# A change to a kernel

A Trainium2 kernel in Tile. Each change is traced through the code before it is run; then its result is given, and at the end why.

## The inputs

The reference program's inputs, by name, type and shape:

~~~text
x: float32 [64, 32, 256]
itok_B_1_198: int32 [64]
itok_B_0_7: int32 [64]
itok_B_0_6: int32 [64]
itok_B_0_15: int32 [64]
L0_cond_weights: float32 [200, 32, 32]
L0_attn_Wq: float32 [2048, 256]
L0_attn_Wk: float32 [2048, 256]
L0_attn_Wv: float32 [2048, 256]
L0_attn_Wg: float32 [2048, 256]
L0_attn_Wo: float32 [256, 2048]
L0_attn_Ws1: float32 [16, 256]
L0_attn_Ws2: float32 [1024, 16]
L0_attn_bs2: float32 [1024]
L0_attn_g_norm_weight: float32 [128]
L0_cond2_Wg: float32 [256, 1024]
L0_cond2_Wu: float32 [256, 1024]
L0_cond2_Wd: float32 [1024, 256]
L0_cond2_Ag: float32 [8, 256, 16]
L0_cond2_Bg: float32 [8, 16, 1024]
L0_cond2_Au: float32 [8, 256, 16]
L0_cond2_Bu: float32 [8, 16, 1024]
L0_cond2_Ad: float32 [8, 1024, 16]
L0_cond2_Bd: float32 [8, 16, 256]
L0_ffn_w1: float32 [682, 256]
L0_ffn_w3: float32 [682, 256]
L0_ffn_w2: float32 [256, 682]
L1_cond_W: float32 [256, 256]
L1_cond_A: float32 [8, 16, 256]
L1_cond_Bm: float32 [8, 256, 16]
L1_cond_scalings: float32 [8]
L1_attn_W_qkv: float32 [256, 768]
L1_attn_b_qkv: float32 [768]
L1_attn_W_dense: float32 [256, 256]
L1_attn_b_dense: float32 [256]
L1_cond2_W: float32 [16, 256, 256]
L1_cond2_b: float32 [16, 256]
L1_ffn_w_gate_up: float32 [1408, 256]
L1_ffn_w_down: float32 [256, 704]
~~~

## The kernel

This version passes the check below. Parts that the changes do not touch are left out, as marked.

~~~python
from contextlib import ExitStack
import numpy as np
import concourse.bass as bass
import concourse.tile as tile
from concourse import mybir
from concourse._compat import with_exitstack
F32 = mybir.dt.float32
I32 = mybir.dt.int32
AF = mybir.ActivationFunctionType
ALU = mybir.AluOpType
AX = mybir.AxisListType
P = 128
B = 64
T = 32
D = 256
NG = 16
# ... lines 17 to 34 left out
    same = p[:, None] // T == p[None, :] // T
# ... lines 36 to 69 left out
):
    nc = tc.nc
    MULT, ADD, SUB, MAX, MIN = ALU.mult, ALU.add, ALU.subtract, ALU.max, ALU.min
    keep = ctx.enter_context(tc.tile_pool(name="keep", bufs=1))
    psum = ctx.enter_context(tc.tile_pool(name="psum", bufs=8, space=bass.MemoryType.PSUM))
    def bank():
        return psum.tile([P, 512], F32, tag="ps", name="ps")
# ... lines 77 to 80 left out
    def const(name):
        lo, hi = _CONST[name]
        return ct[:, lo:hi]
    ident = const("ident")
    xq = []
    for q in range(8):
        t = keep.tile([P, 2, D], F32, tag=f"x{q}", name=f"x{q}")
# ... lines 88 to 90 left out
        xq.append(t)
    xg = [xq[g // 2][:, g % 2, :] for g in range(NG)]
# ... lines 93 to 102 left out
    def idx(name, of=itf):
        lo, hi = _IDX[name]
        return of[:, lo:hi]
    cidx = keep.tile([P, NG], I32, tag="cidx", name="cidx")
    nc.vector.tensor_scalar(cidx, idx("cond_tok"), 32.0, const("p_mod32"), MULT, ADD)
    eidx = keep.tile([P, B], I32, tag="eidx", name="eidx")
    nc.vector.tensor_scalar(eidx, idx("expert"), 128.0, const("p"), MULT, ADD)
    m7 = keep.tile([P, B], F32, tag="m7", name="m7")
    nc.vector.tensor_scalar(m7, idx("lora"), const("adapter"), None, ALU.is_equal)
    m6 = keep.tile([P, B], F32, tag="m6", name="m6")
    nc.vector.tensor_scalar(m6, idx("lora2"), const("adapter"), scal, ALU.is_equal, MULT)
    slots = ctx.enter_context(tc.tile_pool(name="slots", bufs=10))
    def slot(name, shape):
        return slots.tile(shape, F32, tag="slot", name=name)
    kept = ctx.enter_context(tc.tile_pool(name="kept", bufs=1))
    f1 = kept.tile([P, 2, 768], F32, tag="f1", name="f1")
    f3 = kept.tile([P, 2, 768], F32, tag="f3", name="f3")
    f2w = kept.tile([P, 6, D], F32, tag="f2w", name="f2w")
    f13 = kept.tile([P, 2, P], F32, tag="f13", name="f13")
    guT = kept.tile([P, 2, 1408], F32, tag="guT", name="guT")
    dnT = kept.tile([P, 6, D], F32, tag="dnT", name="dnT")
    def largest(s, r, v):
        nc.vector.tensor_reduce(s, v, AX.X, MAX, apply_absolute_value=True)
        nc.vector.tensor_scalar(s, s, 1.0 / 127.0, 1e-8, MULT, MAX)
        nc.vector.reciprocal(r, s)
    def rounded(v, s, r):
        nc.vector.tensor_scalar(v, v, r, ROUND, MULT, ADD)
        nc.vector.tensor_scalar(v, v, ROUND, 127.0, SUB, MIN)
        nc.vector.tensor_scalar(v, v, -127.0, s, MAX, MULT)
    def prepare(pool):
        for t, src in ((f1, f1T), (f3, f3T), (f2w, f2T)):
            nc.scalar.dma_start(out=t, in_=src.rearrange("(c p) f -> p c f", p=P))
        nc.gpsimd.memset(dnT[:64, 5, :], 0.0)
        rows = [(wgu[k * P : (k + 1) * P, :], D) for k in range(11)]
        rows += [(wdown[k * P : (k + 1) * P, :], 704) for k in range(2)]
        tiles = {}
# ... lines 139 to 145 stand in the diff
            flat = t.rearrange("p c f -> p (c f)")
            part = pool.tile([P, 1], F32, tag="part", name="part")
            yield
            nc.vector.tensor_reduce(part, flat, AX.X, ADD, apply_absolute_value=True)
            yield
            ps = bank()
            nc.tensor.matmul(ps[:, :1], lhsT=ones, rhs=part, start=True, stop=True)
            s = pool.tile([P, 1], F32, tag="tsc", name="tsc")
            nc.vector.tensor_scalar(s, ps[:, :1], 1.0 / (682 * 256), None, MULT)
            r = pool.tile([P, 1], F32, tag="trc", name="trc")
            nc.vector.reciprocal(r, s)
            for lo in (0, 768):
                v = flat[:, lo : lo + 768]
                yield
                nc.vector.tensor_scalar(v, v, r, ROUND, MULT, ADD)
                nc.vector.tensor_scalar(v, v, ROUND, 1.0, SUB, MIN)
                yield
                nc.vector.tensor_scalar(v, v, -1.0, s, MAX, MULT)
        for i, t in enumerate((f1, f3)):
            nc.gpsimd.tensor_copy(f13[:, :, i * 64 : (i + 1) * 64], t[:, :, 640:704])
        load_row(0)
        load_row(1)
        for k, (_, n) in enumerate(rows):
# ... lines 169 to 171 left out
            yield
            largest(s, r, t)
            rounded(t, s, r)
            yield
            if k < 11:
                ps = bank()
                for c in range(2):
                    nc.tensor.transpose(ps[:, c * P : (c + 1) * P], t[:, c * P : (c + 1) * P], ident)
                nc.scalar.copy(
                    guT[:, :, k * P : (k + 1) * P], ps[:, :D].rearrange("p (c f) -> p c f", c=2)
                )
            else:
                cols = slice((k - 11) * P, (k - 10) * P)
                ps, p5 = bank(), bank()
                for c in range(4):
                    nc.tensor.transpose(ps[:, c * P : (c + 1) * P], t[:, c * P : (c + 1) * P], ident)
                nc.tensor.transpose(p5[:, :P], t[:, 512:640], ident)
                nc.tensor.transpose(p5[:, P : 2 * P], t[:, 576:704], ident)
# ... lines 190 to 196 stand in the diff
        preparing = prepare(s1.enter_context(tc.tile_pool(name="rows", bufs=2)))
        weights = {}
        def load_weights(hq):
            got = []
            for name, src in (("wq", wqT), ("wk", wkT), ("wv", wvT), ("wg", wgT)):
                t = slot(name, [P, 2, 512])
                cols = slice(hq * 512, (hq + 1) * 512)
                if name in ("wv", "wg"):
                    nc.sync.dma_start(out=t, in_=src[:, cols].rearrange("(c p) f -> p c f", p=P))
                else:
                    for c in range(2):
                        halves = src[c * P : (c + 1) * P, cols].rearrange(
                            "p (h half r) -> p half h r", h=4, half=2
                        )
                        for half in range(2):
                            nc.sync.dma_start(
                                out=t[:, c, half * 256 : (half + 1) * 256].rearrange(
                                    "p (h r) -> p h r", h=4
                                ),
                                in_=halves[:, half, :, :],
                            )
                got.append(t)
            t = slot("wo", [P, 4, D])
# ... lines 220 to 223 left out
        def scale_wo(hq):
            t = weights[hq][4]
            nc.vector.tensor_scalar(t, t, gnwt, None, MULT)
        ws1c = p1.tile([P, 2, 16], F32, tag="ws1c", name="ws1c")
        nc.sync.dma_start(out=ws1c, in_=ws1T.rearrange("(c p) r -> p c r", p=P))
        ws1 = p1.tile([P, 2, 4, 32], F32, tag="ws1", name="ws1")
        nc.vector.memset(ws1, 0.0)
        for i in range(4):
            nc.vector.tensor_copy(ws1[:, :, i, :16], ws1c)
        ws2 = p1.tile([P, 1024], F32, tag="ws2", name="ws2")
        for i in range(4):
            nc.sync.dma_start(out=ws2[32 * i : 32 * i + 17, :], in_=ws2T)
# ... lines 236 to 249 stand in the diff
                w4 = work.tile([P, 4, T], F32, tag="w4", name="w4")
                nc.vector.tensor_tensor(
                    w4,
                    cwt[:, g, :].unsqueeze(1).to_broadcast([P, 4, T]),
                    const("blk4").unsqueeze(2).to_broadcast([P, 4, T]),
                    MULT,
                )
                for c in range(2):
                    nc.tensor.matmul(
                        banks[c][:, gi * P : (gi + 1) * P],
                        lhsT=xg[g][:, c * P : (c + 1) * P],
                        rhs=w4.rearrange("p a b -> p (a b)"),
# ... lines 262 to 280 stand in the diff
        state = [{} for _ in steps]
        def at(i):
            hq, q = steps[i]
            return hq, q, weights[hq], hsT[q // 2], (q % 2) * 256, state[i]
        def project_qk(i, which, pr):
            hq, q, w, hs, lo, s = at(i)
            wt = w[0 if which == "q" else 1]
            ps = bank()
            for half in range(2):
                for c in range(2):
                    nc.tensor.matmul(
                        ps[:, half * 256 : (half + 1) * 256],
                        lhsT=wt[:, c, half * 256 + pr * P : half * 256 + (pr + 1) * P],
# ... lines 294 to 299 left out
            nc.vector.tensor_tensor(by_t(a.rearrange("p h t -> p (h t)")), by_t(ps), cosb, MULT)
            nc.vector.tensor_tensor(by_t(b.rearrange("p h t -> p (h t)")), by_t(ps), sinb, MULT)
            t = work.tile([P, 2, 256], F32, tag=f"{which}T", name=f"{which}T", bufs=2)
            nc.gpsimd.tensor_tensor(t[:, 0, :], a[:, 0, :], b[:, 1, :], SUB)
            nc.gpsimd.tensor_tensor(t[:, 1, :], a[:, 1, :], b[:, 0, :], ADD)
            s[which, pr] = t
        def by_parity(ap):
            return ap.rearrange("p (r e d) -> p r e d", r=2, e=2)
        def project_vg(i, which):
            hq, q, w, hs, lo, s = at(i)
            wt = w[2 if which == "v" else 3]
            for gi in range(2):
                ps = bank()
                for c in range(2):
                    nc.tensor.matmul(
# ... lines 315 to 321 stand in the diff
                    to, of = by_parity(t), by_parity(ps)
                    nc.scalar.activation(to[:, :, 0, :], of[:, :, 0, :], AF.Silu)
                    for half in range(2):
                        here, there = slice(half * 64, half * 64 + 64), slice(64 - half * 64, P - half * 64)
                        nc.scalar.activation(to[here, :, 1, :], of[there, :, 1, :], AF.Silu)
                s[which, gi] = t
# ... lines 328 to 339 stand in the diff
                        c0 = hq * 256 + i * P
                        l, m = ws2[rows, c0 : c0 + P], r[rows, lo : lo + 256]
                    nc.tensor.matmul(
                        banks[i][:, major * 256 : (major + 1) * 256], lhsT=l, rhs=m, start=True, stop=True
                    )
            for i in range(2):
                nc.scalar.activation(es[:, i::2, :], banks[i].rearrange("p (k m) -> p k m", k=2), AF.Exp)
            flat = es.rearrange("p k m -> p (k m)")
            nc.vector.tensor_scalar(flat, flat, E32, 1.0 / E32, MIN, MAX)
            s["es"] = es
        def quarters(product):
            for e in range(2):
                for at in range(2):
                    out = at ^ e
                    product(e, slice(64 * at, 64 * at + 64), slice(64 * out, 64 * out + 64))
        def cumsum(i):
            s = state[i]
            banks = [bank(), bank()]
            for gi in range(2):
                def product(e, rows, out):
                    nc.tensor.matmul(
                        banks[e][out, gi * P : (gi + 1) * P].rearrange("p (r m) -> p r m", r=2),
                        lhsT=const("pair")[rows, :],
                        rhs=by_parity(s["es"][:, gi, :])[rows, :, e, :], start=True, stop=True,
# ... lines 364 to 366 left out
            for e in range(2):
                nc.vector.reciprocal(t[:, e, :], banks[e][:, :256])
            s["enz"] = t
        def scores(i):
            s = state[i]
            banks = [bank(), bank()]
            for gi in range(2):
                for pr in range(2):
                    k = gi * 2 + pr
                    for half in range(2):
                        for e in range(2):
                            r = slice(64 * e, 64 * e + 64)
                            for bp in range(2):
                                tok = slice(gi * P + bp * 64, gi * P + bp * 64 + 64)
                                nc.tensor.matmul(
                                    banks[e][64 * bp : 64 * bp + 64, k * 64 : (k + 1) * 64],
                                    lhsT=s["k", pr][r, half, tok], rhs=s["q", pr][r, half, tok],
                                    start=(half == 0), stop=(half == 1),
                                )
            aT = work.tile([P, 2, 4, 64], F32, tag="aT", name="aT", bufs=1)
            for e in range(2):
                nc.vector.tensor_tensor(
                    aT[:, e, :, :], banks[e][:, :256].rearrange("p (k t) -> p k t", k=4),
                    const("pair_scaled").unsqueeze(1).to_broadcast([P, 4, 64]), MULT,
                )
            s["aT"] = aT
        def attend(i):
            s = state[i]
            banks = [bank(), bank()]
            for k in range(4):
                gi, pr = k // 2, k % 2
                def product(e, rows, out):
                    h = pr * 2 + e
                    nc.tensor.matmul(
                        banks[e][out, k * 64 : (k + 1) * 64], lhsT=s["aT"][rows, e, k, :],
                        rhs=s["es"][rows, gi, h * 64 : (h + 1) * 64], start=True, stop=True,
                    )
                quarters(product)
            ok = work.tile([P, 8, 64], F32, tag="ok", name="ok", bufs=1)
# ... lines 406 to 441 left out
        def mix(i):
            s = state[i]
            banks = [bank(), bank()]
# ... lines 445 to 463 left out
        def values(i):
# ... lines 465 to 467 left out
            po = [bank(), bank()]
            s["po"] = po
            for k in range(4):
                gi, pr = k // 2, k % 2
                def product(e, rows, out):
                    h = pr * 2 + e
                    nc.tensor.matmul(
                        po[e][out, k * P : (k + 1) * P], lhsT=s["w2T"][rows, e, k, :],
                        rhs=s["v", gi][rows, h * P : (h + 1) * P], start=True, stop=True,
                    )
                quarters(product)
            for e in range(2):
                for k in range(4):
                    sq = work.tile([P, P], F32, tag="sq", name="sq", bufs=1)
# ... lines 482 to 485 left out
        def norm(i):
            s = state[i]
            nc.vector.scalar_tensor_tensor(s["f"], s["f"], 1.0 / P, s["e2"], MULT, ADD)
# ... lines 489 to 491 left out
        def gate(i):
# ... lines 493 to 496 left out
            for e in range(2):
                for k in range(4):
                    gi, h = k // 2, k % 2 * 2 + e
                    nc.vector.scalar_tensor_tensor(
                        s["og", gi][:, h, :], s["po"][e][:, k * P : (k + 1) * P],
                        f2[:, e * 4 + k : e * 4 + k + 1], s["g", gi][:, h * P : (h + 1) * P], MULT, MULT,
                    )
        def turn_og(i):
            s = state[i]
            for gi in range(2):
                ps = bank()
                for h in range(4):
                    nc.tensor.transpose(ps[:, h * P : (h + 1) * P], s["og", gi][:, h, :], ident)
                t = work.tile([P, 4, P], F32, tag="ogT", name="ogT")
                to = t.rearrange("p (r e) t -> p r e t", e=2)
                of = ps.rearrange("p (r e t) -> p r e t", r=2, e=2)
                nc.scalar.copy(to[:, :, 0, :], of[:, :, 0, :])
                for half in range(2):
                    here, there = slice(half * 64, half * 64 + 64), slice(64 - half * 64, P - half * 64)
                    nc.scalar.copy(to[:, :, 1, here], of[:, :, 1, there])
                s["ogT", gi] = t
        def leave(i):
            hq, q, w, hs, lo, s = at(i)
            ps = bank()
            for gi in range(2):
                for h in range(4):
                    nc.tensor.matmul(
                        ps[:, gi * D : (gi + 1) * D], lhsT=s["ogT", gi][:, h, :], rhs=w[4][:, h, :],
                        start=(h == 0), stop=(h == 3),
                    )
            xf = xq[q].rearrange("p g f -> p (g f)")
            nc.vector.tensor_tensor(xf, ps, xf, ADD)
            s.clear()
        def turn(n):
# ... lines 531 to 551 stand in the diff
            on(n, project_vg, "g")
# ... lines 553 to 562 stand in the diff
                    scale_wo(n // 8)
        for _ in preparing:
            pass
# ... lines 566 to 604 stand in the diff
    dw = load_w("dw", [P, 2, D], wdense.rearrange("(c p) f -> p c f", p=P))
# ... lines 606 to 746 stand in the diff
        for gi in range(2):
            for o in range(2):
                ps = bank()
                for k in range(2):
                    nc.tensor.matmul(
                        ps[:, :384], lhsT=c["eT"][:, k, gi * P : (gi + 1) * P],
                        rhs=qkvw[:, k, o * 384 : (o + 1) * 384], start=(k == 0), stop=(k == 1),
                    )
                def part(ap, lo, n):
                    return ap.rearrange("p (h s d) -> p s h d", s=3, d=16)[:, lo : lo + n, :, :]
                bias = qkvb[:, o * 384 : (o + 1) * 384]
                nc.vector.tensor_tensor(
                    qk[:, gi, :, o * 8 : (o + 1) * 8, :], part(ps[:, :384], 0, 2), part(bias, 0, 2), ADD
                )
                for e in range(2):
                    def of_head(ap):
                        return part(ap, 2, 1)[:, 0, :, :].rearrange("p (i e) d -> p i e d", e=2)[:, :, e, :]
                    nc.vector.tensor_tensor(
                        vb[:, gi, o * 4 : (o + 1) * 4, e, e * 16 : (e + 1) * 16],
                        of_head(ps[:, :384]), of_head(bias), ADD,
                    )
        ra = work.tile([P, 64, 4], F32, tag="ra4", name="ra4", bufs=1)
        rb = work.tile([P, 64, 4], F32, tag="rb4", name="rb4", bufs=1)
        v = qk.rearrange("p g s h d -> p (g s h) d")
        def freq(name, lo, n):
            return const(name)[:, lo : lo + n].unsqueeze(1).to_broadcast([P, 64, n])
        nc.vector.tensor_tensor(ra, v[:, :, 0:4], freq("cos4", 0, 4), MULT)
        nc.vector.tensor_tensor(rb[:, :, 0:2], v[:, :, 2:4], freq("sin4", 0, 2), MULT)
        nc.vector.tensor_tensor(rb[:, :, 2:4], v[:, :, 0:2], freq("sin4", 2, 2), MULT)
        nc.vector.tensor_tensor(v[:, :, 0:4], ra, rb, ADD)
        c["qk"] = qk
    def turn_qk(ch):
        c = chunks[ch]
        pq, pk = bank(), bank()
        flat = c["qk"].rearrange("p g s h d -> p g s (h d)")
        for which, ps in ((0, pq), (1, pk)):
            for gi in range(2):
                for o in range(2):
                    k = gi * 2 + o
                    nc.tensor.transpose(
                        ps[:, k * P : (k + 1) * P], flat[:, gi, which, o * P : (o + 1) * P], ident
                    )
        qT = work.tile([P, 4, P], F32, tag="qT2", name="qT2", bufs=1)
        nc.scalar.mul(qT.rearrange("p k t -> p (k t)"), pq, 0.25)
        kb = work.tile([P, 16, 2, T], F32, tag="kb", name="kb", bufs=1)
        nc.vector.tensor_tensor(
            kb, by_batch(pk).unsqueeze(2).to_broadcast([P, 16, 2, T]),
            const("head2").unsqueeze(1).unsqueeze(3).to_broadcast([P, 16, 2, T]), MULT,
        )
        c["qT"], c["kb"] = qT, kb
    def attn_scores(ch, k):
        c = chunks[ch]
        if k == 0:
            c["banks"] = [bank() for _ in range(4)]
        banks = c["banks"]
        for b in range(4):
            for i in range(4):
                r = slice(32 * i, 32 * i + 32)
                nc.tensor.matmul(
                    banks[i][32 * b : 32 * b + 32, k * 64 : (k + 1) * 64],
# ... lines 807 to 812 left out
        s = work.tile([P, 2, 16, T], F32, tag="sc", name="sc", bufs=1)
# ... lines 814 to 837 left out
    def attn_values(ch, k):
# ... lines 839 to 841 left out
        banks = c["banks"]
        gi, o = k // 2, k % 2
# ... lines 844 to 860 left out
        ps = bank()
        for gi in range(2):
# ... lines 863 to 871 left out
    def fetch(ch, b):
        got = experts.setdefault(ch, {})
        if b < 8:
            at, table = eidx[:, ch * 8 + b : ch * 8 + b + 1], ew
            t = work.tile([P, 2, D], F32, tag="we", name="we", bufs=8)
            to = t.rearrange("p c f -> p (c f)")
            got[b] = t
        else:
# ... lines 880 to 882 left out
            to = got[8][:, b - 8, :]
        row = work.tile([P, 1], I32, tag="at", name="at", bufs=10)
# ... lines 885 to 893 left out
    def run_experts(ch, groups=(0, 1)):
        c = chunks[ch]
        got = experts[ch]
        bias = got[8]
        ps = bank()
        for gi in groups:
# ... lines 900 to 915 left out
        largest(s[:, :n], r[:, :n], y[:, g, :] if n > 1 else y[:, groups[0], :])
        for i, gi in enumerate(groups):
            rounded(y[:, gi, :], s[:, i : i + 1], r[:, i : i + 1])
    def turn_y(ch, groups=(0, 1)):
        c = chunks[ch]
        turned(lambda gi, k: c["y"][:, gi, k * P : (k + 1) * P], "", None, None, groups, c["y3T"])
    def quant_up(ch, gi):
        c = chunks[ch]
        h = work.tile([P, 704], F32, tag="h", name="h")
        for n in range(2):
            pair = []
            for lo in (n * 352, 704 + n * 352):
                ps = bank()
# ... lines 929 to 933 left out
                pair.append(ps)
            sg = work.tile([P, 352], F32, tag="sg2", name="sg2")
            nc.scalar.activation(sg, pair[0][:, :352], AF.Silu)
            nc.vector.tensor_tensor(h[:, n * 352 : (n + 1) * 352], pair[1][:, :352], sg, MULT)
        c["h", gi] = h
    def quant_h(ch, gi):
        h = chunks[ch]["h", gi]
# ... lines 941 to 944 left out
    def turn_h(ch, gi):
        c = chunks[ch]
        if gi == 0:
            c["h3T"] = work.tile([P, 2, 6, P], F32, tag="h3T", name="h3T", bufs=1)
        h, h3T = c["h", gi], c["h3T"]
        ps, last = bank(), bank()
        for k in range(4):
            nc.tensor.transpose(ps[:, k * P : (k + 1) * P], h[:, k * P : (k + 1) * P], ident)
        for k, lo in ((0, 512), (1, 576)):
            nc.tensor.transpose(last[:, k * P : (k + 1) * P], h[:, lo : lo + P], ident)
        nc.scalar.copy(h3T[:, gi, 0:4, :], ps.rearrange("p (k t) -> p k t", k=4))
        nc.scalar.copy(h3T[:, gi, 4:6, :], last[:, :256].rearrange("p (k t) -> p k t", k=2))
    def quant_down(ch, gi):
        c = chunks[ch]
        apart = ch == 7
        if gi == 0:
            c["res"] = work.tile([P, 2, D], F32, tag="res", name="res", bufs=1)
        if gi == 0 or apart:
            c["last"] = bank()
        ps, res = c["last"], c["res"]
        for k in range(6):
            nc.tensor.matmul(
                ps[:, gi * D : (gi + 1) * D], lhsT=c["h3T"][:, gi, k, :], rhs=dnT[:, k, :],
                start=(k == 0), stop=(k == 5),
            )
        if apart:
            nc.vector.tensor_tensor(res[:, gi, :], ps[:, gi * D : (gi + 1) * D], xq[ch][:, gi, :], ADD)
            nc.sync.dma_start(out=out[ch * 256 + gi * P : ch * 256 + (gi + 1) * P, :], in_=res[:, gi, :])
        elif gi == 1:
            nc.vector.tensor_tensor(res, two(ps), xq[ch], ADD)
            nc.sync.dma_start(
                out=out[ch * 256 : (ch + 1) * 256, :].rearrange("(g p) f -> p g f", p=P), in_=res
            )
    def turn2(n):
        def on(i, f, *a):
# ... lines 980 to 1006 stand in the diff
        on(n - 2, quant_h, 0)
        on(n - 1, fetch, 3)
        on(n, down_adapters)
        on(n - 1, fetch, 4)
        if not last:
            on(n - 2, quant_up, 1)
            on(n - 2, quant_h, 1)
        on(n - 1, fetch, 5)
        on(n, down)
# ... lines 1016 to 1019 left out
        on(n, ffn_up, 0)
        on(n - 1, attn_values, 1)
        on(n, ffn_up, 1)
        on(n - 1, attn_values, 2)
        on(n, ffn_up, 2)
        on(n - 1, attn_values, 3)
        on(n, ffn_up, 3)
        on(n - 1, fetch, 6)
        on(n, ffn_up, 4)
# ... lines 1029 to 1031 left out
        on(n, ffn_up, 5)
# ... lines 1033 to 1038 left out
        on(n, ffn_down)
# ... lines 1040 to 1044 left out
        on(n, linear_in)
# ... lines 1046 to 1050 left out
        on(n, linear_adapters)
        if last:
            on(n - 1, run_experts)
        on(n + 1, tokens_in)
        on(n, linear)
    def drain():
        quant_down(5, 0)
        qkv(7)
# ... lines 1059 to 1080 left out
        quant_down(6, 1)
        run_experts(7, (0,))
        run_experts(7, (1,))
        turn_y(7, (0,))
        quant_up(7, 0)
        quant_h(7, 0)
        turn_y(7, (1,))
        quant_up(7, 1)
        quant_h(7, 1)
# ... lines 1090 to 1096 stand in the diff
        drain()
def kernel(**inputs):
    import concourse.bacc as _bacc
    from concourse.bass_utils import run_bass_kernel_spmd as _run
    a = {k: np.asarray(v) for k, v in inputs.items()}
    def per_token(i):
        return np.repeat(i.reshape(NG, 4).T, T, axis=0)
    def to_all(i):
        return np.broadcast_to(i[None, :], (P, i.shape[0]))
    idxs = np.concatenate(
# ... lines 1107 to 1110 left out
        axis=1,
    )
    def ranks(m):
        return m.transpose(1, 0, 2).reshape(m.shape[1], -1)
    def padded(m, axis):
        pad = [(0, 0), (0, 0)]
        pad[axis] = (0, 768 - m.shape[axis])
        return np.pad(m, pad)
    arrays = {
        "x": a["x"].reshape(B * T, D),
        "consts": _constants(),
        "idxs": idxs,
        "condw": a["L0_cond_weights"].reshape(200 * 32, 32),
# ... lines 1124 to 1129 left out
        "ws2T": np.concatenate([a["L0_attn_Ws2"].T, a["L0_attn_bs2"][None, :]], axis=0),
        "gnw": a["L0_attn_g_norm_weight"][:, None],
        "cg": a["L0_cond2_Wg"],
        "cu": a["L0_cond2_Wu"],
        "cd": a["L0_cond2_Wd"],
        "ag": ranks(a["L0_cond2_Ag"]),
        "bg": a["L0_cond2_Bg"].reshape(P, 1024),
        "au": ranks(a["L0_cond2_Au"]),
        "bu": a["L0_cond2_Bu"].reshape(P, 1024),
        "ad": ranks(a["L0_cond2_Ad"]),
        "bd": a["L0_cond2_Bd"].reshape(P, D),
# ... lines 1141 to 1144 left out
        "laT": a["L1_cond_A"].reshape(P, D).T,
        "lb": a["L1_cond_Bm"].transpose(0, 2, 1).reshape(P, D),
# ... lines 1147 to 1151 left out
        "ew": a["L1_cond2_W"].reshape(16 * P, 2 * D),
# ... lines 1153 to 1158 left out
    for name, v in arrays.items():
        v = np.ascontiguousarray(v)
        sent[f"in_{name}"] = v
        args.append(
            nc.dram_tensor(f"in_{name}", v.shape, mybir.dt.from_np(v.dtype), kind="ExternalInput").ap()
        )
    args.append(nc.dram_tensor("out_0", (B * T, D), F32, kind="ExternalOutput").ap())
# ... lines 1166 to 1169 left out
~~~

## The check

Each version is built for the chip and then run in the instruction-level simulator with its race detector on. The run must end, and the outputs must be finite and agree with the reference within bounds. A version can fail by a data race, a semaphore race, a deadlock, NaN or inf, wrong values, a read of memory that it has not written, or a refusal by the build. The simulator fills memory that was never written with NaN and refuses most reads of bytes that still belong to an earlier tile. Tile gives a tile its slot at its first write; tiles of one tag take their slots in the order in which the code first writes them, while other ready work may be reordered; a deadlock over slots is found when the kernel is built. The race detector takes semaphore waits and drains, with what follows from them, as order. Queue order serves between TensorE's matmuls and transposes, except in the row-tile case below; on another engine it does not order a compute instruction's write after an earlier compute instruction's read, whatever the distance. It also counts as data races, when nothing orders them, two engines on one PSUM bank and 32-partition quadrant, reads included; two matmuls from different row tiles of one tiling mode into one bank and quadrant; and two Pool instructions in which different Q7 cores both read or both write the same 16 partitions, the cores being counted from each operand's start partition. A wait on an engine's compute instruction covers its earlier compute instructions. Most reads of SBUF or PSUM bytes last written under another tensor's name are refused, padding included.

## Change 1, to the kernel above

~~~diff
--- before.py
+++ after.py
@@ -139,7 +139,7 @@
         def load_row(k):
             if k < len(rows):
                 src, n = rows[k]
-                t = pool.tile([P, n], F32, tag=f"row{n}", name=f"row{n}")
+                t = pool.tile([P, n], F32, tag=f"row{n}", name=f"row{n}", bufs=2 if n == D else 1)
                 nc.scalar.dma_start(out=t, in_=src)
                 tiles[k] = t
         for t in (f1, f3, f2w):
@@ -190,7 +190,178 @@
                 nc.scalar.copy(dnT[:, 0:4, cols], ps.rearrange("p (c f) -> p c f", c=4))
                 nc.scalar.copy(dnT[:, 4, cols], p5[:, :P])
                 nc.scalar.copy(dnT[64:, 5, cols], p5[64:, P : 2 * P])
-            load_row(k + 2)
+            if k != 10:
+                load_row(min(k + 2, 12) if k < 12 else 13)
+    def load(to, src):
+        nc.sync.dma_start(out=to, in_=src)
+        return to
+    mlp = {}
+    def load_mlp(part):
+        if part == 0:
+            mlp["adapters"] = adapters = slot("adapters", [P, 1024])
+            agau = adapters[:, :512].rearrange("p (i c r) -> p i c r", i=2, c=2)
+            with nc.allow_non_contiguous_dma(reason="ranks of an adapter"):
+                load(agau[:, 0, :, :], ag.rearrange("(c p) r -> p c r", p=P))
+                load(agau[:, 1, :, :], au.rearrange("(c p) r -> p c r", p=P))
+            mlp["agau"] = agau
+            mlp["la"] = load(
+                adapters[:, 512:768].rearrange("p (c f) -> p c f", c=2), laT.rearrange("(c p) f -> p c f", p=P)
+            )
+            mlp["lbt"] = load(adapters[:, 768:], lb)
+        if part < 2:
+            for name, src in (("cgt", cg), ("cut", cu)):
+                mlp[name, part] = load(
+                    slot(f"{name}{part}", [P, 2, 512]),
+                    src[:, part * 512 : (part + 1) * 512].rearrange("(c p) f -> p c f", p=P),
+                )
+        if part == 0:
+            mlp["bgt"] = load(slot("bgt", [P, 1024]), bg)
+            mlp["but"] = load(slot("but", [P, 1024]), bu)
+        if part == 2:
+            mlp["adt"] = slot("adt", [P, 8, P])
+            with nc.allow_non_contiguous_dma(reason="ranks of an adapter"):
+                load(mlp["adt"], ad.rearrange("(c p) r -> p c r", p=P))
+        if part >= 2:
+            i = part - 2
+            mlp["cdt", i] = load(
+                slot(f"cdt{i}", [P, 4, D]), cd[i * 512 : (i + 1) * 512, :].rearrange("(c p) f -> p c f", p=P)
+            )
+    first = ctx.enter_context(tc.tile_pool(name="first", bufs=1))
+    chunks = [{} for _ in range(8)]
+    def two(ap):
+        return ap.rearrange("p (g f) -> p g f", g=2)
+    def turned(of, name, pool, bufs=None, groups=(0, 1), to=None):
+        ps = bank()
+        for gi in groups:
+            for c in range(2):
+                nc.tensor.transpose(
+                    ps[:, c * 256 + gi * P : c * 256 + (gi + 1) * P], of(gi, c), ident
+                )
+        t = pool.tile([P, 2, 256], F32, tag=name, name=name, bufs=bufs) if to is None else to
+        cols = slice(groups[0] * P, (groups[-1] + 1) * P)
+        nc.scalar.copy(t[:, :, cols], ps.rearrange("p (c t) -> p c t", c=2)[:, :, cols])
+        return t
+    def of_batch(m, ch):
+        return m[:, ch * 8 : ch * 8 + 8].unsqueeze(2).to_broadcast([P, 8, T])
+    def by_batch(ap):
+        return ap.rearrange("p (b t) -> p b t", t=T)
+    def tokens_in(ch):
+        c = chunks[ch]
+        c["xT"] = turned(lambda gi, k: xq[ch][:, gi, k * P : (k + 1) * P], "xT", first, 2)
+    def adapters_in(ch):
+        c = chunks[ch]
+        ps = bank()
+        for i in range(2):
+            for k in range(2):
+                nc.tensor.matmul(
+                    ps[:, i * 256 : (i + 1) * 256], lhsT=mlp["agau"][:, i, k, :], rhs=c["xT"][:, k, :],
+                    start=(k == 0), stop=(k == 1),
+                )
+        u = first.tile([P, 2, 256], F32, tag="u", name="u")
+        for i in range(2):
+            nc.vector.tensor_tensor(
+                by_batch(u[:, i, :]), by_batch(ps[:, i * 256 : (i + 1) * 256]), of_batch(m7, ch), MULT
+            )
+        c["u"] = u
+        c["hT"] = first.tile([P, 8, 256], F32, tag="hT", name="hT")
+    def gate_up(ch, k):
+        c = chunks[ch]
+        cols = slice(k * P, (k + 1) * P)
+        part = slice(k % 4 * P, (k % 4 + 1) * P)
+        ps = bank()
+        for i, (wt, bt) in enumerate(((mlp["cgt", k // 4], mlp["bgt"]), (mlp["cut", k // 4], mlp["but"]))):
+            o = ps[:, i * 256 : (i + 1) * 256]
+            for j in range(2):
+                nc.tensor.matmul(o, lhsT=wt[:, j, part], rhs=c["xT"][:, j, :], start=(j == 0), stop=False)
+            nc.tensor.matmul(o, lhsT=bt[:, cols], rhs=c["u"][:, i, :], start=False, stop=True)
+        sg = first.tile([P, 256], F32, tag="sg", name="sg", bufs=2)
+        nc.scalar.activation(sg, ps[:, :256], AF.Silu)
+        nc.vector.tensor_tensor(c["hT"][:, k, :], ps[:, 256:], sg, MULT)
+    def down_adapters(ch):
+        c = chunks[ch]
+        ps = bank()
+        for k in range(8):
+            nc.tensor.matmul(
+                ps[:, :256], lhsT=mlp["adt"][:, k, :], rhs=c["hT"][:, k, :], start=(k == 0), stop=(k == 7)
+            )
+        ud = big.tile([P, 256], F32, tag="ud", name="ud")
+        nc.vector.tensor_tensor(by_batch(ud), by_batch(ps[:, :256]), of_batch(m7, ch), MULT)
+        c["ud"] = ud
+    def down(ch):
+        c = chunks[ch]
+        ps = bank()
+        for i in range(2):
+            o = ps[:, i * 256 : (i + 1) * 256]
+            for k in range(8):
+                nc.tensor.matmul(
+                    o, lhsT=mlp["cdt", k // 4][:, k % 4, i * P : (i + 1) * P], rhs=c["hT"][:, k, :],
+                    start=(k == 0), stop=False,
+                )
+            nc.tensor.matmul(o, lhsT=bdt[:, i * P : (i + 1) * P], rhs=c["ud"], start=False, stop=True)
+        yT = big.tile([P, 2, 256], F32, tag="yT", name="yT")
+        nc.scalar.copy(yT.rearrange("p c t -> p (c t)"), ps)
+        c["yT"] = yT
+        c["gT"] = first.tile([P, 8, 256], F32, tag="hT", name="gT")
+    def ffn_up(ch, k):
+        c = chunks[ch]
+        yT, gT = c["yT"], c["gT"]
+        ps = bank()
+        sg = first.tile([P, 256], F32, tag="sg", name="sg", bufs=2)
+        if k < 5:
+            for i, wt in enumerate((f1, f3)):
+                for j in range(2):
+                    nc.tensor.matmul(
+                        ps[:, i * 256 : (i + 1) * 256], lhsT=wt[:, j, k * P : (k + 1) * P],
+                        rhs=yT[:, j, :], start=(j == 0), stop=(j == 1),
+                    )
+            nc.scalar.activation(sg, ps[:, :256], AF.Silu)
+            nc.vector.tensor_tensor(gT[:, k, :], ps[:, 256:], sg, MULT)
+        else:
+            for j in range(2):
+                nc.tensor.matmul(
+                    ps[:, :256], lhsT=f13[:, j, :], rhs=yT[:, j, :], start=(j == 0), stop=(j == 1)
+                )
+            nc.scalar.activation(sg[:64, :], ps[:64, :256], AF.Silu)
+            nc.vector.tensor_tensor(gT[:64, 5, :], ps[64:, :256], sg[:64, :], MULT)
+    def ffn_down(ch):
+        c = chunks[ch]
+        ps = bank()
+        for gi in range(2):
+            for k in range(6):
+                n = P if k < 5 else 64
+                nc.tensor.matmul(
+                    ps[:, gi * D : (gi + 1) * D], lhsT=c["gT"][:n, k, gi * P : (gi + 1) * P],
+                    rhs=f2w[:n, k, :], start=(k == 0), stop=(k == 5),
+                )
+        x = xq[ch].rearrange("p g f -> p (g f)")
+        nc.vector.tensor_tensor(x, ps, x, ADD)
+    def linear_in(ch):
+        c = chunks[ch]
+        c["xT"] = turned(lambda gi, k: xq[ch][:, gi, k * P : (k + 1) * P], "xT", first, 2)
+        nc.gpsimd.tensor_tensor(xq[ch], xq[ch], db.unsqueeze(1).to_broadcast([P, 2, D]), ADD)
+    def linear_adapters(ch):
+        c = chunks[ch]
+        ps = bank()
+        for k in range(2):
+            nc.tensor.matmul(
+                ps[:, :256], lhsT=mlp["la"][:, k, :], rhs=c["xT"][:, k, :], start=(k == 0), stop=(k == 1)
+            )
+        xa = big.tile([P, 256], F32, tag="xa", name="xa")
+        nc.vector.tensor_tensor(by_batch(xa), by_batch(ps[:, :256]), of_batch(m6, ch), MULT)
+        c["xa"] = xa
+    def linear(ch):
+        c = chunks[ch]
+        ps = bank()
+        for i in range(2):
+            o = ps[:, i * 256 : (i + 1) * 256]
+            for k in range(2):
+                nc.tensor.matmul(
+                    o, lhsT=lw[:, k, i * P : (i + 1) * P], rhs=c["xT"][:, k, :], start=(k == 0), stop=False
+                )
+            nc.tensor.matmul(o, lhsT=mlp["lbt"][:, i * P : (i + 1) * P], rhs=c["xa"], start=False, stop=True)
+        eT = big.tile([P, 2, 256], F32, tag="eT", name="eT", bufs=2)
+        nc.scalar.copy(eT.rearrange("p c t -> p (c t)"), ps)
+        c["eT"] = eT
     with ExitStack() as s1:
         p1 = s1.enter_context(tc.tile_pool(name="p1", bufs=1))
         work = s1.enter_context(tc.tile_pool(name="work", bufs=2))
@@ -236,14 +407,14 @@
         load_weights(0)
         load_weights(1)
         cwt = p1.tile([P, NG, T], F32, tag="cwt", name="cwt")
-        for g in range(NG):
-            nc.gpsimd.indirect_dma_start(
-                out=cwt[:, g, :], out_offset=None, in_=condw,
-                in_offset=bass.IndirectOffsetOnAxis(ap=cidx[:, g : g + 1], axis=0),
-            )
-        hsT = []
-        for q in range(4):
-            t = p1.tile([P, 2, 512], F32, tag=f"hsT{q}", name=f"hsT{q}")
+        def gather(q):
+            for g in range(q * 4, q * 4 + 4):
+                nc.gpsimd.indirect_dma_start(
+                    out=cwt[:, g, :], out_offset=None, in_=condw,
+                    in_offset=bass.IndirectOffsetOnAxis(ap=cidx[:, g : g + 1], axis=0),
+                )
+        hsT = [p1.tile([P, 2, 512], F32, tag=f"hsT{q}", name=f"hsT{q}") for q in range(4)]
+        def condition(q):
             banks = [bank(), bank()]
             for gi in range(4):
                 g = q * 4 + gi
@@ -262,19 +433,23 @@
                         start=True, stop=True,
                     )
             for c in range(2):
-                nc.scalar.copy(t[:, c, :], banks[c])
-            hsT.append(t)
-        rT = []
-        for q in range(4):
-            t = p1.tile([P, 512], F32, tag=f"rT{q}", name=f"rT{q}")
+                nc.scalar.copy(hsT[q][:, c, :], banks[c])
+        rT = [p1.tile([P, 512], F32, tag=f"rT{q}", name=f"rT{q}") for q in range(2)]
+        def low_rank(q):
+            half = slice(q % 2 * 64, q % 2 * 64 + 64)
             ps = bank()
             for c in range(2):
                 nc.tensor.matmul(
                     ps, lhsT=ws1[:, c, :, :].rearrange("p i r -> p (i r)"), rhs=hsT[q][:, c, :],
                     start=(c == 0), stop=(c == 1),
                 )
-            nc.scalar.activation(t, ps, AF.Identity, bias=const("row16"))
-            rT.append(t)
+            nc.scalar.activation(rT[q // 2][half, :], ps[half, :], AF.Identity, bias=const("row16")[half, :])
+        for q in range(4):
+            gather(q)
+        for q in range(4):
+            condition(q)
+        for q in range(4):
+            low_rank(q)
         cosb = const("cos").unsqueeze(1).to_broadcast([P, 16, T])
         sinb = const("sin").unsqueeze(1).to_broadcast([P, 16, T])
         steps = [(hq, q) for hq in range(4) for q in range(8)]
@@ -315,7 +490,7 @@
                         ps, lhsT=hs[:, c, lo + gi * P : lo + (gi + 1) * P], rhs=wt[:, c, :],
                         start=(c == 0), stop=(c == 1),
                     )
-                t = work.tile([P, 512], F32, tag=which, name=which, bufs=4)
+                t = work.tile([P, 512], F32, tag=which, name=which, bufs=2 if which == "v" else 3)
                 if which == "v":
                     nc.scalar.copy(t, ps)
                 else:
@@ -328,12 +503,12 @@
         E32 = float(np.exp(np.float32(32.0)))
         def slots_exp(i):
             hq, q, w, hs, lo, s = at(i)
-            r = rT[q // 2]
+            r, low = rT[q // 4], q // 2 % 2 * 64
             es = work.tile([P, 4, 256], F32, tag="es", name="es")
             banks = [bank(), bank()]
             for major in range(2):
                 for i in range(2):
-                    rows = slice(32 * i, 32 * i + 17)
+                    rows = slice(low + 32 * i, low + 32 * i + 17)
                     if major == 0:
                         l, m = r[rows, lo + i * P : lo + (i + 1) * P], ws2[rows, hq * 256 : (hq + 1) * 256]
                     else:
@@ -531,21 +706,35 @@
             def on(i, f, *a):
                 if 0 <= i < len(steps):
                     f(i, *a)
+            def more(count=1):
+                if n >= len(steps) - 1:
+                    for _ in range(count):
+                        next(beyond)
             def ahead():
                 if 2 <= n < len(steps):
                     next(preparing, None)
             on(n, scores)
+            if n == len(steps):
+                more(2)
             on(n - 1, mix)
             on(n + 1, slots_exp)
+            if n == len(steps) - 1:
+                more()
             on(n - 2, leave)
+            if n < len(steps) + 1:
+                more()
             on(n + 1, project_qk, "q", 0)
             on(n + 1, project_qk, "k", 0)
             on(n - 1, values)
             on(n, attend)
+            if n < len(steps) + 1:
+                more()
             on(n + 1, cumsum)
             on(n - 1, norm)
             on(n + 1, project_qk, "q", 1)
             on(n + 1, project_qk, "k", 1)
+            if n == len(steps):
+                more(2)
             on(n - 1, gate)
             on(n, weigh)
             on(n, project_vg, "v")
@@ -553,10 +742,23 @@
             ahead()
             on(n, turn_qe)
             on(n - 1, turn_og)
+            if n == len(steps):
+                more()
             ahead()
         with tc.manual_schedule():
+            def chunk_0():
+                tokens_in(0)
+                yield
+                adapters_in(0)
+                yield
+                for k in range(8):
+                    gate_up(0, k)
+                    yield
+            beyond = chunk_0()
             for n in range(-1, len(steps) + 2):
                 turn(n)
+                if n in (25, 30, 31, 33):
+                    load_mlp((25, 30, 31, 33).index(n))
                 if n in (8, 16):
                     load_weights(n // 8 + 1)
                 if n % 8 == 0 and n < 32:
@@ -566,39 +768,9 @@
     w = ctx.enter_context(tc.tile_pool(name="w", bufs=1))
     big = ctx.enter_context(tc.tile_pool(name="big", bufs=1))
     work = ctx.enter_context(tc.tile_pool(name="work2", bufs=2))
-    def load(to, src):
-        nc.sync.dma_start(out=to, in_=src)
-        return to
     def load_w(name, shape, src):
         return load(w.tile(shape, F32, tag=name, name=name), src)
-    adapters = slot("adapters", [P, 1024])
-    agau = adapters[:, :512].rearrange("p (i c r) -> p i c r", i=2, c=2)
-    with nc.allow_non_contiguous_dma(reason="ranks of an adapter"):
-        load(agau[:, 0, :, :], ag.rearrange("(c p) r -> p c r", p=P))
-        load(agau[:, 1, :, :], au.rearrange("(c p) r -> p c r", p=P))
-    cgt, cut = [], []
-    def load_gate_up(half):
-        for to, name, src in ((cgt, "cgt", cg), (cut, "cut", cu)):
-            to.append(load(
-                slot(f"{name}{half}", [P, 2, 512]),
-                src[:, half * 512 : (half + 1) * 512].rearrange("(c p) f -> p c f", p=P),
-            ))
-    load_gate_up(0)
-    bgt = load(slot("bgt", [P, 1024]), bg)
-    but = load(slot("but", [P, 1024]), bu)
-    load_gate_up(1)
-    adt = slot("adt", [P, 8, P])
-    with nc.allow_non_contiguous_dma(reason="ranks of an adapter"):
-        load(adt, ad.rearrange("(c p) r -> p c r", p=P))
-    cdt = [
-        load(slot(f"cdt{i}", [P, 4, D]), cd[i * 512 : (i + 1) * 512, :].rearrange("(c p) f -> p c f", p=P))
-        for i in range(2)
-    ]
     bdt = load_w("bdt", [P, D], bd)
-    la = adapters[:, 512:768].rearrange("p (c f) -> p c f", c=2)
-    lbt = adapters[:, 768:]
-    load(la, laT.rearrange("(c p) f -> p c f", p=P))
-    load(lbt, lb)
     lw = load_w("lw", [P, 2, D], lwT.rearrange("(c p) f -> p c f", p=P))
     qkvw = load_w("qkvw", [P, 2, 768], wqkv.rearrange("(c p) f -> p c f", p=P))
     qkvb = load_w("qkvb", [P, 768], bqkv.partition_broadcast(P))
@@ -606,141 +778,6 @@
     db = load_w("db", [P, D], bdense.partition_broadcast(P))
     vb = w.tile([P, 2, 8, 2, 32], F32, tag="vb", name="vb")
     nc.gpsimd.memset(vb.rearrange("p g i e d -> p (g i e d)"), 0.0)
-    chunks = [{} for _ in range(8)]
-    def two(ap):
-        return ap.rearrange("p (g f) -> p g f", g=2)
-    def turned(of, name, pool, bufs=None, groups=(0, 1), to=None):
-        ps = bank()
-        for gi in groups:
-            for c in range(2):
-                nc.tensor.transpose(
-                    ps[:, c * 256 + gi * P : c * 256 + (gi + 1) * P], of(gi, c), ident
-                )
-        t = pool.tile([P, 2, 256], F32, tag=name, name=name, bufs=bufs) if to is None else to
-        cols = slice(groups[0] * P, (groups[-1] + 1) * P)
-        nc.scalar.copy(t[:, :, cols], ps.rearrange("p (c t) -> p c t", c=2)[:, :, cols])
-        return t
-    def of_batch(m, ch):
-        return m[:, ch * 8 : ch * 8 + 8].unsqueeze(2).to_broadcast([P, 8, T])
-    def by_batch(ap):
-        return ap.rearrange("p (b t) -> p b t", t=T)
-    def tokens_in(ch):
-        c = chunks[ch]
-        c["xT"] = turned(lambda gi, k: xq[ch][:, gi, k * P : (k + 1) * P], "xT", big, 2)
-    def adapters_in(ch):
-        c = chunks[ch]
-        ps = bank()
-        for i in range(2):
-            for k in range(2):
-                nc.tensor.matmul(
-                    ps[:, i * 256 : (i + 1) * 256], lhsT=agau[:, i, k, :], rhs=c["xT"][:, k, :],
-                    start=(k == 0), stop=(k == 1),
-                )
-        u = big.tile([P, 2, 256], F32, tag="u", name="u")
-        for i in range(2):
-            nc.vector.tensor_tensor(
-                by_batch(u[:, i, :]), by_batch(ps[:, i * 256 : (i + 1) * 256]), of_batch(m7, ch), MULT
-            )
-        c["u"] = u
-        c["hT"] = big.tile([P, 8, 256], F32, tag="hT", name="hT")
-    def gate_up(ch, k):
-        c = chunks[ch]
-        cols = slice(k * P, (k + 1) * P)
-        part = slice(k % 4 * P, (k % 4 + 1) * P)
-        ps = bank()
-        for i, (wt, bt) in enumerate(((cgt[k // 4], bgt), (cut[k // 4], but))):
-            o = ps[:, i * 256 : (i + 1) * 256]
-            for j in range(2):
-                nc.tensor.matmul(o, lhsT=wt[:, j, part], rhs=c["xT"][:, j, :], start=(j == 0), stop=False)
-            nc.tensor.matmul(o, lhsT=bt[:, cols], rhs=c["u"][:, i, :], start=False, stop=True)
-        sg = work.tile([P, 256], F32, tag="sg", name="sg")
-        nc.scalar.activation(sg, ps[:, :256], AF.Silu)
-        nc.vector.tensor_tensor(c["hT"][:, k, :], ps[:, 256:], sg, MULT)
-    def down_adapters(ch):
-        c = chunks[ch]
-        ps = bank()
-        for k in range(8):
-            nc.tensor.matmul(
-                ps[:, :256], lhsT=adt[:, k, :], rhs=c["hT"][:, k, :], start=(k == 0), stop=(k == 7)
-            )
-        ud = big.tile([P, 256], F32, tag="ud", name="ud")
-        nc.vector.tensor_tensor(by_batch(ud), by_batch(ps[:, :256]), of_batch(m7, ch), MULT)
-        c["ud"] = ud
-    def down(ch):
-        c = chunks[ch]
-        ps = bank()
-        for i in range(2):
-            o = ps[:, i * 256 : (i + 1) * 256]
-            for k in range(8):
-                nc.tensor.matmul(
-                    o, lhsT=cdt[k // 4][:, k % 4, i * P : (i + 1) * P], rhs=c["hT"][:, k, :],
-                    start=(k == 0), stop=False,
-                )
-            nc.tensor.matmul(o, lhsT=bdt[:, i * P : (i + 1) * P], rhs=c["ud"], start=False, stop=True)
-        yT = big.tile([P, 2, 256], F32, tag="yT", name="yT")
-        nc.scalar.copy(yT.rearrange("p c t -> p (c t)"), ps)
-        c["yT"] = yT
-        c["gT"] = big.tile([P, 8, 256], F32, tag="hT", name="gT")
-    def ffn_up(ch, k):
-        c = chunks[ch]
-        yT, gT = c["yT"], c["gT"]
-        ps = bank()
-        sg = work.tile([P, 256], F32, tag="sg", name="sg")
-        if k < 5:
-            for i, wt in enumerate((f1, f3)):
-                for j in range(2):
-                    nc.tensor.matmul(
-                        ps[:, i * 256 : (i + 1) * 256], lhsT=wt[:, j, k * P : (k + 1) * P],
-                        rhs=yT[:, j, :], start=(j == 0), stop=(j == 1),
-                    )
-            nc.scalar.activation(sg, ps[:, :256], AF.Silu)
-            nc.vector.tensor_tensor(gT[:, k, :], ps[:, 256:], sg, MULT)
-        else:
-            for j in range(2):
-                nc.tensor.matmul(
-                    ps[:, :256], lhsT=f13[:, j, :], rhs=yT[:, j, :], start=(j == 0), stop=(j == 1)
-                )
-            nc.scalar.activation(sg[:64, :], ps[:64, :256], AF.Silu)
-            nc.vector.tensor_tensor(gT[:64, 5, :], ps[64:, :256], sg[:64, :], MULT)
-    def ffn_down(ch):
-        c = chunks[ch]
-        ps = bank()
-        for gi in range(2):
-            for k in range(6):
-                n = P if k < 5 else 64
-                nc.tensor.matmul(
-                    ps[:, gi * D : (gi + 1) * D], lhsT=c["gT"][:n, k, gi * P : (gi + 1) * P],
-                    rhs=f2w[:n, k, :], start=(k == 0), stop=(k == 5),
-                )
-        x = xq[ch].rearrange("p g f -> p (g f)")
-        nc.vector.tensor_tensor(x, ps, x, ADD)
-    def linear_in(ch):
-        c = chunks[ch]
-        c["xT"] = turned(lambda gi, k: xq[ch][:, gi, k * P : (k + 1) * P], "xT", big, 2)
-        nc.gpsimd.tensor_tensor(xq[ch], xq[ch], db.unsqueeze(1).to_broadcast([P, 2, D]), ADD)
-    def linear_adapters(ch):
-        c = chunks[ch]
-        ps = bank()
-        for k in range(2):
-            nc.tensor.matmul(
-                ps[:, :256], lhsT=la[:, k, :], rhs=c["xT"][:, k, :], start=(k == 0), stop=(k == 1)
-            )
-        xa = big.tile([P, 256], F32, tag="xa", name="xa")
-        nc.vector.tensor_tensor(by_batch(xa), by_batch(ps[:, :256]), of_batch(m6, ch), MULT)
-        c["xa"] = xa
-    def linear(ch):
-        c = chunks[ch]
-        ps = bank()
-        for i in range(2):
-            o = ps[:, i * 256 : (i + 1) * 256]
-            for k in range(2):
-                nc.tensor.matmul(
-                    o, lhsT=lw[:, k, i * P : (i + 1) * P], rhs=c["xT"][:, k, :], start=(k == 0), stop=False
-                )
-            nc.tensor.matmul(o, lhsT=lbt[:, i * P : (i + 1) * P], rhs=c["xa"], start=False, stop=True)
-        eT = big.tile([P, 2, 256], F32, tag="eT", name="eT", bufs=2)
-        nc.scalar.copy(eT.rearrange("p c t -> p (c t)"), ps)
-        c["eT"] = eT
     def qkv(ch):
         c = chunks[ch]
         qk = work.tile([P, 2, 2, 16, 16], F32, tag="qk", name="qk", bufs=1)
@@ -980,27 +1017,35 @@
             if 0 <= i < 8:
                 f(i, *a)
         last = n == 7
-        on(n, adapters_in)
-        on(n - 1, qkv)
-        on(n, gate_up, 0)
-        on(n, gate_up, 1)
+        begun = n == 0
+        if not begun:
+            on(n, adapters_in)
+            on(n - 1, qkv)
+            on(n, gate_up, 0)
+            on(n, gate_up, 1)
         on(n - 1, turn_qk)
-        on(n, gate_up, 2)
+        if not begun:
+            on(n, gate_up, 2)
         on(n - 2, experts_in)
-        on(n, gate_up, 3)
+        if not begun:
+            on(n, gate_up, 3)
         on(n - 1, attn_scores, 0)
         on(n - 2, run_experts)
         on(n - 1, attn_scores, 1)
-        on(n, gate_up, 4)
+        if not begun:
+            on(n, gate_up, 4)
         on(n - 1, attn_scores, 2)
-        on(n, gate_up, 5)
+        if not begun:
+            on(n, gate_up, 5)
         on(n - 1, attn_scores, 3)
         on(n - 1, fetch, 0)
-        on(n, gate_up, 6)
+        if not begun:
+            on(n, gate_up, 6)
         on(n - 1, attn_exp)
         on(n - 1, fetch, 1)
         on(n - 2, turn_y)
-        on(n, gate_up, 7)
+        if not begun:
+            on(n, gate_up, 7)
         on(n - 1, attn_weights)
         on(n - 1, fetch, 2)
         on(n - 2, quant_up, 0)
@@ -1090,7 +1135,6 @@
         for gi in range(2):
             turn_h(7, gi)
             quant_down(7, gi)
-    tokens_in(0)
     with tc.manual_schedule():
         for n in range(8):
             turn2(n)
~~~

### Trace

**1. Hunks in order.**
- `load_row`: tag `row704` drops to one buffer, `row256` keeps two; the end-of-loop load skips k = 10.
- `load_mlp` and the MLP helpers move ahead of `s1`; slot loads come in four parts; `xT`, `u`, `hT`/`gT`, `sg` move to a new pool `first`.
- `gather`, `condition`, `low_rank` become functions; `rT` goes from four tiles to two, each holding two halves.
- `v` goes from 4 buffers to 2, `g` from 4 to 3.
- `slots_exp` reads `rT[q // 4]` at `low` 0 or 64.
- `turn` gains `more`, which runs chunk 0's `tokens_in`, `adapters_in` and eight `gate_up`.
- The loop calls `load_mlp` after turns 25, 30, 31, 33.
- The old loads and helpers go; `turn2(0)` skips the work already done; the late `tokens_in(0)` goes.

**2. Row buffers.** Are all 13 rows loaded, each once? Before the loop: 0 and 1. `min(k + 2, 12)` for k = 0 gives 2, for k = 8 gives 10, for k = 9 gives 11. At k = 10 nothing is loaded. At k = 11, `min(13, 12)` is 12; at k = 12, row 13 fails `k < len(rows)`. Row 12 takes the single `row704` slot after row 11's transposes have been issued, so for that slot the scalar queue's DMA waits only for work earlier in the code. The early load that would have blocked, at k = 10, is exactly the one skipped.

**3. `rT` halves.** A step's q uses conditioning group q // 2. `low_rank(j)` writes `rT[j // 2]` at rows `j % 2 * 64`. The reader has `rT[q // 4]`, `q // 2 % 2 * 64`. For q = 0: tile 0, rows 0. For q = 3: group 1, tile 0, rows 64. For q = 7: group 3, tile 1, rows 64. They agree.

Are rows 64..80 and 96..112 meaningful? `ws1[:, :, i, :16]` is filled for all four i, so PSUM rows 64 and 96 repeat the 16 ranks, and rows 16..31 of each block are zero. `ws2[32 * i : 32 * i + 17, :]` is loaded for four i. The bias row needs `row16` to be 1 at 80 and 112. Its definition is left out; the previous activation applied it to all 128 rows, but only blocks 0 and 1 were read. Fourfold copies in `ws1` and `ws2` fit a period of 32, without proving it. No fault is printed.

ACT reads `ps[half, :]` with output and bias on the same partitions, all 64 written, so no unwritten byte is read.

**4. Row tiles.** Operands now start at 0/32 or 64/96, both sides using `rows`. The Trainium skill's TensorE page allows tile positions 0/32/64/96. In one call, i = 0 goes only to `banks[0]` and i = 1 only to `banks[1]`, for both values of `major`. Thus no bank receives two row tiles in one tenancy. A bank's next tenant starts after the ACT exponential has released it, and that read waited for the earlier matmuls.

**5. `v` and `g` counts.** In turn n, `values(n-1)` reads both `v` tiles of n-1 before `project_vg(n, "v")` writes two more; two buffers suffice. `gate(n-1)` reads `g` of n-1 before `project_vg(n, "g")`. With three buffers, gi = 0 takes the spare and gi = 1 waits for a DVE read already issued.

Could `og` alias `g`? `turn_og(n-1)` comes after `project_vg(n, "g")`, so an alias would need four buffers. The creation of `s["og", gi]` is in lines 493 to 496, left out. The printed store uses its own `s["og", gi]` key with a 3-D index, against a 2-D `g`, which suggests a tile of its own. No cycle is shown.

**6. Weight slots.** Ten slots: hq0 and hq1 fill them, hq2 reuses hq0's, hq3 reuses hq1's.
- After turn 25, part 0 takes five: `adapters`, `cgt0`, `cut0`, `bgt`, `but`. hq2 covers steps 16..23, and `leave(23)`, the last reader of its `wo`, ran in turn 25.
- After turn 30, `cgt1` and `cut1` take wq and wk of hq3; `project_qk` of step 31 ran in turn 30.
- After turn 31, `adt` and `cdt0` take wv and wg; `project_vg(31)` has just run.
- After turn 33, `cdt1` takes `wo`; `leave(31)` has just run.

That is 5 + 2 + 2 + 1 = 10, and each owner's last reader is earlier in the code. For its slot, no SP load of `load_mlp` waits for a later instruction.

**7. Generator count.** `next(beyond)` without a default raises on an eleventh call. Turn 31: one under `n == len(steps) - 1`, one after `leave`, one after `attend`: 3. Turn 32: 2 + 1 + 1 + 2 + 1 = 7. Turn 33: every condition is false. The total is 10, matching ten yields, with `gate_up(0, 7)` last. A count ending exactly on the limit is safe here.

**8. Data for the early chunk 0.** `tokens_in(0)` runs in turn 31 and reads `xq[0]`. Its last update is by step 24 (hq 3, q 0), whose `leave` is in turn 26. `agau` was loaded after turn 25, before `adapters_in` in turn 31. `gate_up(0, 0)` needs part 0; k = 4..7 in turn 32 need part 1, from turn 30. `m7` is early. `bdt`, `big`, `lw` and `db` are closure names bound before `turn2` calls their users.

**9. PSUM banks.** Does the extra work recall `po` before `gate` frees it? A middle turn allocates attend 2, cumsum 2 and project 2 between `values` and `gate`: eight with `po`. In turn 31 the n+1 calls vanish: attend 2 + gate_up 1. In turn 32: gate_up 1 + 2. Both stay below eight. Before `mix(31)`, the two banks of `more(2)` replace those of the absent `scores(32)`, so even a bank kept by unprinted code meets no heavier demand there. Each added bank is read by ACT or DVE within its own helper.

**10. Second phase.** `hT` and `gT` share one buffer. For chunk 0, `down` has issued its readers before `gT` is first written, and `gate_up(1, 0)` follows `ffn_down(0)`. `xT` has two buffers across `tokens_in(0)`, `linear_in(0)`, `tokens_in(1)`; the third waits for gate_up reads long issued. `turn2(0)` skips `adapters_in` and all eight `gate_up`; the grouped `qkv` would have been called with -1, so nothing is lost. `tokens_in(1)` still runs at the end.

**11. Space.** `first` adds 4096 + 2048 + 8192 + 2048 = 16384 bytes per partition during `s1`. Savings there are rT 4096, v 4096, g 2048, row704 2816: 13056. Growth is 3328 bytes. The total cannot be formed, since `consts` and several tiles are left out. Later the pieces only change pools.

**12. Weighing.** No printed line shows a fault. The riskiest new access is `slots_exp` reading rows 64..112 of `rT` and `ws2`, closed by the four-copy loops of `ws1` and `ws2`, with `row16` unseen. Lesser doubts are space and an unseen `og` alias. The forecast is that the check is met.

Verdict before the run: it passes the check (chance of passing: 83 in 100).

### Result

The version passed the check.

## Why change 1 passed

A near version deadlocked:

~~~text
DeadlockException: Deadlock detected!
Tile cut0_7670 (needed by I-7671, InstDMACopy from kernel.py::195) is waiting for a slot of tag 'slot' of pool 'slots' (bufs=10); all of that tag's slots are held by adapters_7663, cgt0_7668, wg_2789, wg_5086, wk_5079, wo_2791, wo_5088, wq_5074, wv_2787, wv_5084.
Tile row704_6778 (needed by I-6779, InstDMACopy from kernel.py::143) is waiting for a slot of tag 'row704' (without tag= or offset=, a tile's tag is its name) of pool 'rows' (bufs=1); all of that tag's slots are held by row704_6491.
If the tiles on a line above must be live at the same time, raise bufs= for their tag or give some of them another tag.
[cut]
~~~

From that version to this one:

~~~diff
--- before.py
+++ after.py
@@ -191,5 +191,6 @@
                 nc.scalar.copy(dnT[:, 4, cols], p5[:, :P])
                 nc.scalar.copy(dnT[64:, 5, cols], p5[64:, P : 2 * P])
-            load_row(k + 2)
+            if k != 10:
+                load_row(min(k + 2, 12) if k < 12 else 13)
     def load(to, src):
         nc.sync.dma_start(out=to, in_=src)
~~~

The place where it could most easily have broken is the single `row704` buffer, from `bufs=2 if n == D else 1`. The `rows` list has 11 entries of width `D`, then two of width 704, so k = 11 and k = 12 share that buffer.

The near version called `load_row(k + 2)` at every k. At k = 10 it asked for row 12 while row 11, loaded at k = 9, had not been processed. The message says so: `row704_6778` waits for a slot held by `row704_6491`, likely rows 12 and 11.

The load is `nc.scalar.dma_start`. Row 11's transposes come only in iteration 11, after work from the turns whose PSUM copies and activations run on the same scalar engine behind the waiting load. Hence, likely, the cycle. The `cut0_7670` line fits as a consequence: likely the readers of the older `wv`, `wg` and `wo` never ran.

The two changed lines remove this. `if k != 10` skips the early load, and `min(k + 2, 12)` at k = 11 loads row 12 after row 11's reductions, rounding and transposes stand earlier in the code. At k = 12, 13 fails `k < len(rows)`.

The rule, that a tile waits for its tag's slot and a slot deadlock is found at build, comes from the check's description and the message.

On a chip. No chip run of this version is shown, and a pass in the simulator leaves that open.

The trace in hindsight. The forecast was right. Step 2 decided it: it ran k = 9, 10, 11 and 12 and named the k = 10 load as the one that would have blocked. Step 12 nevertheless ranked `slots_exp` as the riskiest access, while the near run broke at `row704`.

Recounted: 10 slots in step 6, 3 + 7 = 10 generator calls in step 7, and 16384 − 13056 = 3328 bytes in step 11 all hold.

Steps 3, 5 and 11 leaned on left-out lines. The pass settles for the check that the space suffices, that three `g` buffers do not deadlock, and that `row16` serves the upper blocks.

To carry over. When a prefetched tag is cut to one buffer, find the trip whose load asks for the next tile before the current one's last reader in the code, and check what else queues behind that load on its engine.
